# A change to a kernel

A Trainium2 kernel in raw Bass. Each change is traced through the code before it is run; then its result is given, and at the end why.

## The inputs

From the reference program:

~~~python
kernel_name = 'mk_xattn_ffn_d2_seqx_r8_1f18a5'
~~~

The reference program's inputs, by name, type and shape:

~~~text
x: float32 [8, 128, 128]
ctx_768: float32 [8, 128, 96]
L0_xattn_Wq: float32 [128, 128]
L0_xattn_bq: float32 [128]
L0_xattn_Wkv: float32 [256, 96]
L0_xattn_bkv: float32 [256]
L0_xattn_Wo: float32 [128, 128]
L0_xattn_bo: float32 [128]
L0_ffn_router_w: float32 [8, 128]
L0_ffn_expert_fc: float32 [8, 128, 512]
L0_ffn_expert_proj: float32 [8, 128, 512]
L1_xattn_Wq: float32 [128, 128]
L1_xattn_bq: float32 [128]
L1_xattn_Wk: float32 [96, 128]
L1_xattn_bk: float32 [128]
L1_xattn_Wv: float32 [96, 128]
L1_xattn_bv: float32 [128]
L1_xattn_Wo: float32 [128, 128]
L1_xattn_bo: float32 [128]
L1_ffn_Wg: float32 [128, 8]
L1_ffn_bg: float32 [8]
L1_ffn_W1: float32 [8, 128, 256]
L1_ffn_b1: float32 [8, 256]
L1_ffn_W2: float32 [8, 256, 128]
L1_ffn_b2: float32 [8, 128]
~~~

## The kernel

This version passes the check below. Parts that the changes do not touch are left out, as marked.

~~~python
# ... lines 1 to 6 stand in the diff
E = 8
F0, F1 = 4 * D, 2 * D
N = B * L
P = 128
C0, C1 = F0 // P, F1 // P
TILES = (N + E * (P - 1)) // P
XS_PARTS = [(0, 2), (2, 8), (8, TILES)]
# ... lines 14 to 25 stand in the diff
        out[name] = (at, at + n)
        at += n
    return out, at
A_AT, A_N = columns(A_COLS)
R_AT, R_N = columns(R_COLS)
def build(nc, x_in, ctx_in, wa_in, wr_in, fc_in, proj_in, w1_in, w2_in, b2_in, out):
    fp32, bf16, i32 = mybir.dt.float32, mybir.dt.bfloat16, mybir.dt.int32
    ALU, ACT, AX = mybir.AluOpType, mybir.ActivationFunctionType, mybir.AxisListType.X
    AXY = mybir.AxisListType.XY
# ... lines 35 to 37 left out
    with ctx:
        def sb(name, shape, dt=fp32):
            return ctx.enter_context(nc.sbuf_tensor(name, shape, dt))
        def sem(name):
            return ctx.enter_context(nc.semaphore(name))
        ident = sb("ident", [P, P])
# ... lines 44 to 52 stand in the diff
        upto = sb("upto", [P, E, E])
        tile_no = sb("tile_no", [P, TILES])
        wa = sb("wa", [P, A_N])
        wr = sb("wr", [P, R_N])
        ctxT = sb("ctxT", [DC, B * M])
        fc = sb("fc", [P, E, F0])
# ... lines 59 to 62 left out
        def wcol(layer, name):
            if layer == 0 and name in A_AT:
                lo, hi = A_AT[name]
                return wa[:, lo:hi]
            lo, hi = R_AT[name + str(layer) if name in ("wo", "bo") else name]
            return wr[:, lo:hi]
# ... lines 69 to 85 stand in the diff
        OT = sb("OT", [P, B, L])
        stats = sb("stats", [P, B, 6])
# ... lines 88 to 90 left out
        qk_sums = sb("qk_sums", [P, 16])
        ctxsum = sb("ctxsum", [DC, B])
        vmean = sb("vmean", [P, B])
        tn2 = sb("tn2", [P, 16])
        nan_rows = sb("nan_rows", [P, 1])
        nan_any = sb("nan_any", [P, 1], i32)
# ... lines 97 to 123 left out
        gates = sb("gates", [P, B, E])
        gT = sb("gT", [E, B, L])
# ... lines 126 to 132 stand in the diff
        dve_const = sem("dve_const")
        dve_chain, act_chain, pool_chain = sem("dve_chain"), sem("act_chain"), sem("pool_chain")
# ... lines 135 to 146 stand in the diff
            sem(n) for n in ("scattered", "xsT_ps", "xsT_sb", "fc_rdy", "h_ps", "h_relu", "h_sq", "yt_ps", "yt_sb"))
        lg1_ps, lg1_sub, lg1_exp, gates_rdy, gT_ps, gT_sb, b2_ps, b2_added = (
            sem(n) for n in ("lg1_ps", "lg1_sub", "lg1_exp", "gates_rdy", "gT_ps", "gT_sb", "b2_ps", "b2_added"))
        up_ps, hT_rdy, dn_ps, x_exp = (sem(n) for n in ("up_ps", "hT_rdy", "dn_ps", "x_exp"))
        s_out = sem("s_out")
        xs_in = [sem(f"xs_in{i}") for i in range(len(XS_PARTS))]
# ... lines 153 to 161 stand in the diff
            sp.dma_start(ctxT[:], ctx_in).then_inc(s_ctx, 16)
            sp.dma_start(wa[:, 0:A_FIRST], wa_in[:, 0:A_FIRST]).then_inc(s_wa, 16)
            sp.dma_start(wa[:, A_FIRST:A_N], wa_in[:, A_FIRST:A_N]).then_inc(s_wq, 16)
            sp.dma_start(wr[:], wr_in).then_inc(s_wr, 16)
            sp.dma_start(proj[:], proj_in).then_inc(s_fc, 16)
            sp.dma_start(b2[:], b2_in).then_inc(s_b2, 16)
            sp.dma_start(w1[:, 0, :], w1_in[0]).then_inc(s_w12[0], 16)
            sp.dma_start(w2[:, 0], w2_in[0]).then_inc(s_w12[0], 16)
            sp.dma_start(w1[:, 1, :], w1_in[1]).then_inc(s_w12[1], 16)
            sp.dma_start(w2[:, 1], w2_in[1]).then_inc(s_w12[1], 16)
# ... lines 172 to 194 stand in the diff
                sp.dma_start(w2[:, e % 2], w2_in[e]).then_inc(s_w12[e % 2], 16)
            for half in range(2):
                sp.wait_ge(x_exp, 2 * (E - 1) + half + 1)
                sp.dma_start(out.rearrange("(b t) d -> t b d", t=L)[:, 4 * half:4 * half + 4, :],
                             xr[:, 4 * half:4 * half + 4, :]).then_inc(s_out, 16)
            sp.wait_ge(s_out, 32)
        @block.gpsimd
        def _(pool):
            count = [0]
            def link(ins):
                count[0] += 1
                ins.then_inc(pool_chain, 1)
                pool.wait_ge(pool_chain, count[0])
# ... lines 208 to 211 left out
            nc.gpsimd.memset(zeros[:], 0.0).then_inc(pool_const, 1)
# ... lines 213 to 222 left out
            def rsqrt(k, half):
                pool.wait_ge(ln_var, 2 * k + half + 1)
                sl = slice(4 * half, 4 * half + 4)
                nc.gpsimd.tensor_tensor(rstd[:, sl], ve[:, sl], minus_half[:, sl], ALU.pow).then_inc(ln_rstd, 1)
            def add_bo(layer, k):
                pool.wait_ge(s_wr, 16)
                for half in range(2):
                    pool.wait_ge(ln_norm, 2 * k + half + 1)
                    sl = slice(4 * half, 4 * half + 4)
                    nc.gpsimd.tensor_tensor(xr[:, sl, :], xr[:, sl, :],
                                            wcol(layer, "bo").unsqueeze(1).to_broadcast([P, 4, D]),
                                            ALU.add).then_inc(bo_added, 1)
# ... lines 235 to 247 left out
            for b in range(B):
                pool.indirect_dma_start(yg[:, b, :], None, slots_y,
                                        bass.IndirectOffsetOnAxis(slot_i[:, b:b + 1], 0)).then_inc(gathered[b], 16)
                if b == 5:
# ... lines 252 to 258 stand in the diff
            act.dma_start(xr[:], x_in.rearrange("(b t) d -> t b d", t=L)).then_inc(s_x, 16)
            count = [0]
            def link(ins):
                count[0] += 1
                ins.then_inc(act_chain, 1)
                act.wait_ge(act_chain, count[0])
            def ln_evac(k):
                for half in range(2):
                    act.wait_ge(ln_tr, 2 * k + half + 1)
                    if k == 1 and half == 0:
                        act.wait_ge(q_ps, 8)
                    if k == 2 and half == 0:
                        act.wait_ge(lg_ps, 1)
# ... lines 272 to 333 stand in the diff
                expert = act.value_load(eid[0:1, t:t + 1], min_val=0, max_val=E - 1)
                if t >= 2:
# ... lines 336 to 342 stand in the diff
            fc_copy(1)
            for t in range(TILES):
                act.wait_ge(h_ps, t + 1)
                if t >= 2:
                    act.wait_ge(h_sq, t - 1)
                nc.scalar.activation(hr[:, t % 2, :], ps[:, t % 2, :], ACT.Relu).then_inc(h_relu, 1)
# ... lines 349 to 355 stand in the diff
            nc.scalar.activation(pr[:], lg[:], ACT.Exp, scale=1.0 / TEMP).then_inc(lg1_exp, 1)
            def gates_evac():
                act.wait_ge(gT_ps, 1)
                nc.scalar.activation(gT[:].rearrange("p b l -> p (b l)"), ps[0:E, 6:8, :].rearrange("p a n -> p (a n)"),
                                     ACT.Copy).then_inc(gT_sb, 1)
            for e in range(E):
                act.wait_ge(s_w12[e % 2], 32 * (e // 2 + 1))
                for half in range(2):
                    for c in range(C1):
# ... lines 365 to 367 left out
                        nc.scalar.activation(hT[:, half, c, :], ps[:, 2 * half + c, :], ACT.Gelu,
                                             bias=w1[:, e % 2, F1 + c:F1 + c + 1]).then_inc(hT_rdy, 1)
# ... lines 370 to 372 left out
        def _(dve):
            count = [0]
            def link(ins):
                count[0] += 1
                ins.then_inc(dve_chain, 1)
                dve.wait_ge(dve_chain, count[0])
            def ln_stats(k, half):
                bs = range(4 * half, 4 * half + 4)
                sl = slice(4 * half, 4 * half + 4)
# ... lines 382 to 387 left out
                nc.vector.tensor_scalar(ve[:, sl], mv[:, sl, 1], LN_EPS, None, ALU.add).then_inc(ln_var, 1)
# ... lines 389 to 398 left out
            def v_evac(layer, bank):
                dve.wait_ge(v_ps, layer + 1)
                src = ps[:, bank:bank + 2, :].rearrange("p k (q g x) -> p (k q) g x", g=4, x=16)
                dst = vaug[:].rearrange("p b (c j g) x -> p (b c) j g x", c=2, j=2)
                for j in range(2):
# ... lines 404 to 425 stand in the diff
                    link(nc.vector.reciprocal(rc[:, b % 2, :].rearrange("p (q j) -> p q j", j=2), t[:, :, 16:18]))
                    if layer * B + b >= 2:
                        dve.wait_ge(a_ps, layer * B + b - 1)
                    nc.vector.tensor_tensor(
                        att[:, b % 2, :].rearrange("p (q j d) -> p q j d", j=2, d=DH),
                        t[:, :, 0:16].rearrange("p q (j d) -> p q j d", d=DH),
                        rc[:, b % 2, :].rearrange("p (q j) -> p q j", j=2).unsqueeze(3).to_broadcast([P, 8, 2, DH]),
                        ALU.mult).then_inc(att_sb, 1)
                def ot(b):
                    dve.wait_ge(a_ps, BB(layer, b))
                    ins = nc.vector.tensor_scalar(OT[:, b, :], ps[:, 7, 256:384], wcol(layer, "bv"), None, ALU.add)
                    if layer == 1:
                        link(ins)
                        ins = nc.vector.copy_predicated(OT[:, b, :], nan_any[:, 0:1].to_broadcast([P, L]),
                                                        vmean[:, b:b + 1].to_broadcast([P, L]))
                    ins.then_inc(ot_sb, 1)
                def add_and_stats(half):
# ... lines 443 to 489 stand in the diff
                link(nc.vector.tensor_tensor(eq[:], eq[:], rank_down[:].unsqueeze(1).to_broadcast([P, B, E]), ALU.mult))
                link(nc.vector.tensor_reduce(lgm[:], eq[:], axis=AX, op=ALU.max))
                return nc.vector.tensor_tensor(onehot[:], eq[:], lgm[:].unsqueeze(2).to_broadcast([P, B, E]), ALU.is_equal)
            link(nc.vector.memset(vaug[:], 0.0))
            va = vaug[:].rearrange("p b (c j g) x -> p (b c) j g x", c=2, j=2)
# ... lines 495 to 526 stand in the diff
            first_max(lg, m1, oh).then_inc(oh_rdy, 1)
            dve.wait_ge(cum_ps, 1)
            link(nc.vector.tensor_scalar(tiles_i[:], ps[:, 7, 64:72], float(P - 1), None, ALU.add))
# ... lines 530 to 535 left out
            link(nc.vector.tensor_tensor(oh2[:], ps[:, 7, 0:64].rearrange("p (b e) -> p b e", e=E),
                                         base[:].unsqueeze(1).to_broadcast([P, B, E]), ALU.add))
            link(nc.vector.tensor_tensor(oh2[:], oh2[:], oh[:], ALU.mult))
            link(nc.vector.tensor_reduce(slot_f[:], oh2[:], axis=AX, op=ALU.add))
            nc.vector.tensor_copy(slot_i[:], slot_f[:]).then_inc(slot_rdy, 1)
            link(nc.vector.tensor_tensor(cmp[:], ends[:].unsqueeze(1).to_broadcast([P, TILES, E]),
# ... lines 542 to 548 stand in the diff
            def xsT_evac(t):
                dve.wait_ge(xsT_ps, t + 1)
# ... lines 551 to 553 left out
            def y_evac(t):
# ... lines 555 to 557 left out
                nc.vector.tensor_copy(ys[:, t % 2, :], ps[:, 3, 0:D]).then_inc(yt_sb, 1)
            xsT_evac(0)
            for t in range(TILES):
# ... lines 561 to 565 left out
                nc.vector.tensor_tensor(h2[:, t % 2, :], hr[:, t % 2, :], hr[:, t % 2, :], ALU.mult).then_inc(h_sq, 1)
# ... lines 567 to 569 left out
            for half in range(2):
                for b in range(4 * half, 4 * half + 4):
                    dve.wait_ge(gathered[b], 16)
                    ins = nc.vector.tensor_tensor(xr[:, b, :], xr[:, b, :], yg[:, b, :], ALU.add)
                link(ins)
# ... lines 575 to 581 stand in the diff
                                         wcol(1, "bg").unsqueeze(1).to_broadcast([P, B, E]), ALU.add))
            link(nc.vector.tensor_reduce(m1[:], lg[:], axis=AX, op=ALU.max))
            nc.vector.tensor_tensor(lg[:], lg[:], m1[:].unsqueeze(2).to_broadcast([P, B, E]), ALU.subtract).then_inc(lg1_sub, 1)
            dve.wait_ge(lg1_exp, 1)
            link(nc.vector.tensor_reduce(gsum[:], pr[:], axis=AX, op=ALU.add))
# ... lines 587 to 616 left out
        def _(pe):
            mm = nc.tensor.matmul
            def k_proj(layer, bank):
                for i in range(8):
                    half, k = i // 4, i % 4
                    if i >= 4:
                        pe.wait_ge(k_sb, 8 * layer + i - 3)
                    mm(ps[:, bank + k, :], wcol(layer, "wk")[0:DC, P * k:P * k + P],
                       ctxT[:, 512 * half:512 * half + 512], start=True, stop=True).then_inc(k_ps, 1)
# ... lines 626 to 630 left out
            def ln_transpose(k):
                for half in range(2):
                    pe.wait_ge(ln_norm, 2 * k + half + 1)
                    for i in range(4):
                        ins = nc.tensor.transpose(ps[:, 4 + half, 128 * i:128 * i + 128], xn[:, 4 * half + i, :], ident[:])
                    ins.then_inc(ln_tr, 1)
            def q_proj(layer):
                for i in range(8):
# ... lines 639 to 687 stand in the diff
                def a_transpose(b):
                    pe.wait_ge(att_sb, BB(layer, b))
# ... lines 690 to 729 stand in the diff
            pe.wait_ge(s_wa, 16)
            k_proj(0, 0)
            v_proj(0, 6)
# ... lines 733 to 742 stand in the diff
                if b % 4 == 0:
                    pe.wait_ge(ln_xT, 3 + b // 4)
                ins = mm(ps[:, 6, E * b:E * b + E], xT[:, L * b:L * b + L], wcol(0, "rw"), start=True, stop=True)
# ... lines 746 to 756 left out
            pe.wait_ge(k_sb, 16)
            v_proj(1, 6)
            def xs_transpose(t):
# ... lines 760 to 764 left out
                nc.tensor.transpose(ps[:, 2, 0:P], xs[:, t, :], ident[:]).then_inc(xsT_ps, 1)
# ... lines 766 to 792 left out
            down(TILES - 1)
# ... lines 794 to 801 stand in the diff
                if b % 4 == 0:
                    pe.wait_ge(ln_xT, 7 + b // 4)
                ins = mm(ps[:, 6, E * b:E * b + E], xT[:, L * b:L * b + L], wcol(1, "wg"), start=True, stop=True)
# ... lines 805 to 845 left out
def kernel(**inputs):
    import numpy as np
    import concourse.bacc as bacc
    from concourse.bass_utils import run_bass_kernel_spmd
    def get(name):
        return np.asarray(inputs[name])
    def rows(a):
# ... lines 853 to 880 stand in the diff
        ctxT=get("ctx_768").reshape(B * M, DC).T,
        wa=np.concatenate([layer0[n] for n in A_COLS], axis=1),
        wr=np.concatenate([rest[n] for n in R_COLS], axis=1),
        fc=get("L0_ffn_expert_fc").transpose(1, 0, 2),
        proj=get("L0_ffn_expert_proj").reshape(E, D, C0, P).transpose(3, 0, 2, 1),
# ... lines 886 to 897 left out
~~~

## The check

Each version is built for the chip and then run in the instruction-level simulator with its race detector on. The run must end, and the outputs must be finite and agree with the reference within bounds. A version can fail by a data race, a semaphore race, a deadlock, NaN or inf, wrong values, a read of memory that it has not written, or a refusal by the build. The simulator fills memory that was never written with NaN and refuses most reads of bytes that still belong to an earlier tile.

## Change 1, to the kernel above

~~~diff
--- before.py
+++ after.py
@@ -1,6 +1,7 @@
 import concourse.bass as bass
 from concourse import mybir
 from contextlib import ExitStack
+import math
 B, L, D = 8, 128, 128
 M, DC = 128, 96
 H, DH = 16, 8
@@ -14,12 +15,19 @@
 SCALE = float(DH) ** -0.5
 CLAMP = 10000.0 / SCALE
 TEMP = 5.0
+LAG = 5
+VLAG = LAG + 1
+STEPS = 2 * B + LAG + 3
+PTR = 8
+TRR = 4
+FLOOR = 2.0 ** -96
+FLOOR_SHIFT = -CLAMP + 96 * math.log(2.0) / SCALE
 GATE_EPS = 1e-9
 LN_EPS = 1e-5
-A_COLS = dict(wk=512, wv=128, bk=4, bkl=4, bv=1, bq=4, bql=4, wq=512)
-R_COLS = dict(wo0=128, bo0=128, rw=8, wk=512, wv=128, wq=512, bq=4, bql=4, bk=4, bkl=4, bv=1, wo1=128, bo1=128,
+A_COLS = dict(wk=512, wv=128, bk=4, bv=1, bq=4, wq=512)
+R_COLS = dict(wo0=128, bo0=128, rw=8, wk=512, wv=128, wq=512, bq=4, bk=4, bv=1, wo1=128, bo1=128,
               wg=8, bg=8)
-A_FIRST = 512 + 128 + 4 + 4 + 1
+A_FIRST = 512 + 128 + 4 + 1
 def columns(sizes):
     at, out = 0, {}
     for name, n in sizes.items():
@@ -44,9 +52,8 @@
         ones_bf = sb("ones_bf", [P, P], bf16)
         ones = sb("ones", [P, P])
         before = sb("before", [P, P], bf16)
-        head_rows = sb("head_rows", [P, 4])
-        lo_q = sb("lo_q", [P, 1])
-        lo_k = sb("lo_k", [P, 1])
+        shift_row = sb("shift_row", [P, 1])
+        bk4 = sb("bk4", [P, 2, 4])
         zeros = sb("zeros", [P, D])
         minus_half = sb("minus_half", [P, B])
         rank_down = sb("rank_down", [P, E])
@@ -69,17 +76,14 @@
         xr = sb("xr", [P, B, D])
         xn = sb("xn", [P, B, D])
         xT = sb("xT", [P, N])
-        f32r = mybir.dt.float32r
-        qk4 = sb("qk4", [P, 4, N], f32r)
-        k4 = [fc[:].rearrange("p e f -> p (e f)").rearrange("p (k n) -> p k n", k=4).bitcast(f32r), qk4]
-        split = sb("split", [P, 2, 512], f32r)
-        kmask = sb("kmask", [P, 4, B, 4, M], f32r)
+        q4 = sb("q4", [P, 4, N])
+        k4 = sb("k4", [P, 4, N])
         vaug = sb("vaug", [P, B, H, 32])
         work = sb("work", [P, 4096])
         work2 = sb("work2", [P, 2048])
-        S_sb = work[:].rearrange("p (b u n) -> p b u n", b=2, u=2)
         mx = sb("mx", [P, B, H])
-        PT = work2[:].rearrange("p (k n) -> p k n", k=4)
+        mT = sb("mT", [H, TRR, L])
+        PT = sb("PT", [P, PTR, 512])
         osb = sb("osb", [P, 2, 256])
         rc = sb("rc", [P, 2, H])
         att = sb("att", [P, 2, D])
@@ -126,7 +130,6 @@
         hT = work2[:].rearrange("p (h c n) -> p h c n", h=2, c=C1)
         ps = ctx.enter_context(nc.psum_tensor("ps", [P, 8, 512], fp32))
         s_x, s_ctx, s_wa, s_wq, s_wr = sem("s_x"), sem("s_ctx"), sem("s_wa"), sem("s_wq"), sem("s_wr")
-        qk_hi = sem("qk_hi")
         s_fc, s_b2, s_zero = sem("s_fc"), sem("s_b2"), sem("s_zero")
         s_w12 = [sem("s_w12_0"), sem("s_w12_1")]
         pool_const = sem("pool_const")
@@ -135,12 +138,13 @@
         ln_var, ln_rstd, ln_norm, ln_tr, ln_xT = (sem(n) for n in ("ln_var", "ln_rstd", "ln_norm", "ln_tr", "ln_xT"))
         bo_added = sem("bo_added")
         k_ps, k_sb, v_ps, v_sb, q_ps, q_sb = (sem(n) for n in ("k_ps", "k_sb", "v_ps", "v_sb", "q_ps", "q_sb"))
-        kmask_dve, kmask_act, kmask_dma = sem("kmask_dve"), sem("kmask_act"), sem("kmask_dma")
-        guard_in, guard_cnt, guard_tot = (
-            sem(n) for n in ("guard_in", "guard_cnt", "guard_tot"))
-        s_ps, s_sub, p_rdy, pt_ps, pt_sb, o_ps, o_sb, t_ps, att_sb, a_ps, ot_sb, y_ps, x_attn = (
-            sem(n) for n in ("s_ps", "s_sub", "p_rdy", "pt_ps", "pt_sb", "o_ps", "o_sb", "t_ps", "att_sb",
-                             "a_ps", "ot_sb", "y_ps", "x_attn"))
+        guard_in, guard_cnt, guard_tot, guard_done = (
+            sem(n) for n in ("guard_in", "guard_cnt", "guard_tot", "guard_done"))
+        s_ps, s_top, top_clip, m_ps, m_sb = (sem(n) for n in ("s_ps", "s_top", "top_clip", "m_ps", "m_sb"))
+        t_row = [sem(f"t_row{i}") for i in range(TRR)]
+        st_ps, p_exp, p_clamp = sem("st_ps"), sem("p_exp"), sem("p_clamp")
+        o_ps, o_sb, t_ps, att_sb, a_ps, ot_sb, y_ps = (
+            sem(n) for n in ("o_ps", "o_sb", "t_ps", "att_sb", "a_ps", "ot_sb", "y_ps"))
         lg_ps, oh_rdy, cum_ps, slot_rdy, eid_rdy = (
             sem(n) for n in ("lg_ps", "oh_rdy", "cum_ps", "slot_rdy", "eid_rdy"))
         scattered, xsT_ps, xsT_sb, fc_rdy, h_ps, h_relu, h_sq, yt_ps, yt_sb = (
@@ -153,9 +157,9 @@
         y_out = [sem(f"y_out{i}") for i in range(2)]
         gathered = [sem(f"gathered{b}") for b in range(B)]
         CONSTS = 6
-        BU = lambda l, b, u: (l * B + b) * 2 + u + 1
-        BK = lambda l, b, k: (l * B + b) * 4 + k + 1
+        SB = lambda l, j: 4 * B * l + j + 1
         BB = lambda l, b: l * B + b + 1
+        y_bank = lambda half: (4 * B + half) % 3
         block = ctx.enter_context(nc.Block())
         @block.sync
         def _(sp):
@@ -172,23 +176,21 @@
             sp.wait_ge(pool_const, CONSTS)
             sp.dma_start(slots_x.rearrange("(t p) d -> p t d", p=P),
                          zeros[:].unsqueeze(1).to_broadcast([P, TILES, D])).then_inc(s_zero, 16)
-            sp.wait_ge(kmask_dve, 2)
-            sp.wait_ge(kmask_act, 2)
             sp.dma_start(fc[:], fc_in).then_inc(s_fc, 16)
+            def shift_rows(layer):
+                for b in range(B):
+                    sp.wait_ge(m_sb, BB(layer, b))
+                    for k in range(4):
+                        sp.dma_start(q4[DH:P:32, k, L * b:L * b + L],
+                                     mT[4 * k:4 * k + 4, b % TRR, :]).then_inc(t_row[b % TRR], 16)
+            shift_rows(0)
             sp.wait_ge(scattered, 16 * B)
             for i, (lo, hi) in enumerate(XS_PARTS):
                 sp.dma_start(xs[:, lo:hi, :], slots_x.rearrange("(t p) d -> p t d", p=P)[:, lo:hi, :]).then_inc(xs_in[i], 16)
-            sp.wait_ge(k_sb, 16)
-            sp.wait_ge(s_ps, BU(0, B - 1, 1))
-            def keys_in(i):
-                sp.dma_start(kmask[DH * i:DH * (i + 1), :, :, i % 4, :].rearrange("p k b m -> p (k b) m").bitcast(fp32),
-                             k4[1][DH * i:DH * (i + 1), :, :].rearrange("p k (b m) -> p (k b) m", m=M).bitcast(fp32))\
-                    .then_inc(kmask_dma, 16)
-            keys_in(H - 1)
             for t in range(TILES):
-                keys_in(t)
                 sp.wait_ge(yt_sb, t + 1)
                 sp.dma_start(slots_y[t * P:(t + 1) * P, :], ys[:, t % 2, :]).then_inc(y_out[t % 2], 16)
+            shift_rows(1)
             for e in range(2, E):
                 sp.wait_ge(dn_ps, 2 * (e - 1))
                 sp.dma_start(w1[:, e % 2, :], w1_in[e]).then_inc(s_w12[e % 2], 16)
@@ -252,7 +254,11 @@
                     rsqrt(2, 0)
             rsqrt(2, 1)
             add_bo(1, 2)
-            rsqrt(3, 0)
+            for j in range(4 * B):
+                if j == 4 * B - 4:
+                    rsqrt(3, 0)
+                pool.wait_ge(p_exp, SB(1, j))
+                nc.gpsimd.tensor_scalar(PT[:, j % PTR, :], PT[:, j % PTR, :], 1.0, FLOOR, ALU.min, ALU.max).then_inc(p_clamp, 1)
             rsqrt(3, 1)
         @block.scalar
         def _(act):
@@ -272,62 +278,50 @@
                     if k == 3 and half == 0:
                         act.wait_ge(q_ps, 16)
                     nc.scalar.activation(xT[:, 512 * half:512 * half + 512], ps[:, 4 + half, :], ACT.Copy).then_inc(ln_xT, 1)
-            def hi_parts(layer, is_k, bank):
-                produced = k_ps if is_k else q_ps
-                mask, bias = (lo_k, wcol(layer, "bkl")) if is_k else (lo_q, wcol(layer, "bql"))
+            def heads_evac(layer, is_k, bank=0):
+                made, done = (k_ps, k_sb) if is_k else (q_ps, q_sb)
+                bias = bk4[:, layer, :] if is_k else wcol(layer, "bq")
+                dst = k4 if is_k else q4
                 for i in range(8):
-                    act.wait_ge(produced, 8 * layer + i + 1)
-                    n = 16 * layer + (0 if is_k else 8) + i
-                    if n >= 2:
-                        of_q, before_layer, at = (n - 2) // 8 % 2, (n - 2) // 16, (n - 2) % 8
-                        act.wait_ge(q_sb if of_q else k_sb, 8 * before_layer + at + 1)
-                    nc.scalar.activation(split[:, n % 2, :], ps[:, bank + i % 4, :], ACT.Identity,
-                                         scale=mask[:, 0:1], bias=bias[:, i % 4:i % 4 + 1],
-                                         accum_out=qk_sums[:, n % 16:n % 16 + 1]).then_inc(qk_hi, 1)
+                    act.wait_ge(made, 8 * layer + i + 1)
+                    half, k = i // 4, i % 4
+                    at = i if is_k else 8 + i
+                    from_bank = bank + k if is_k else i
+                    nc.scalar.activation(dst[:, k, 512 * half:512 * half + 512], ps[:, from_bank, :], ACT.Identity,
+                                         bias=bias[:, k:k + 1],
+                                         accum_out=qk_sums[:, at:at + 1] if layer else None).then_inc(done, 1)
             def attention(layer):
-                def exp(b, u):
-                    act.wait_ge(s_sub, BU(layer, b, u))
-                    z = S_sb[:, b % 2, u, :]
-                    if layer == 0:
-                        nc.scalar.activation(z, z, ACT.Exp, scale=SCALE).then_inc(p_rdy, 1)
-                    else:
-                        link(nc.scalar.activation(z, z, ACT.Relu, scale=-1.0))
-                        nc.scalar.activation(z, z, ACT.Exp, scale=-SCALE).then_inc(p_rdy, 1)
-                def pt_evac(b, k):
-                    act.wait_ge(pt_ps, BK(layer, b, k))
-                    if layer + b > 0:
-                        act.wait_ge(o_ps, 4 * (layer * B + b - 1) + k + 1)
-                    nc.scalar.activation(PT[:, k, :], ps[:, 4 + k % 2, :], ACT.Copy).then_inc(pt_sb, 1)
+                def exp(j):
+                    act.wait_ge(st_ps, SB(layer, j))
+                    if SB(layer, j) > PTR:
+                        act.wait_ge(o_ps, SB(layer, j) - PTR)
+                    nc.scalar.activation(PT[:, j % PTR, :], ps[:, 3 + j % 3, :], ACT.Exp, scale=SCALE).then_inc(p_exp, 1)
+                def top_evac(b):
+                    act.wait_ge(m_ps, BB(layer, b))
+                    if BB(layer, b) > TRR:
+                        act.wait_ge(t_row[b % TRR], 64 * ((BB(layer, b) - 1) // TRR))
+                    nc.scalar.activation(mT[:, b % TRR, :], ps[0:H, 7, 384:512], ACT.Copy).then_inc(m_sb, 1)
                 def o_evac(b):
-                    act.wait_ge(o_ps, 4 * (layer * B + b) + 4)
+                    act.wait_ge(o_ps, SB(layer, 4 * b + 3))
                     if layer * B + b >= 2:
                         act.wait_ge(t_ps, layer * B + b - 1)
                     nc.scalar.activation(osb[:, b % 2, :], ps[:, 6, 0:256], ACT.Copy).then_inc(o_sb, 1)
-                exp(0, 0)
-                exp(0, 1)
-                for b in range(B):
-                    for u in range(2):
-                        pt_evac(b, 2 * u)
-                        pt_evac(b, 2 * u + 1)
-                        if b + 1 < B:
-                            exp(b + 1, u)
-                    o_evac(b)
+                for n in range(STEPS):
+                    m = n - LAG
+                    if 0 <= m < 2 * B:
+                        exp(2 * m)
+                    if n % 2 == 0 and 2 <= n <= 2 * B:
+                        top_evac(n // 2 - 1)
+                    if 0 <= m < 2 * B:
+                        exp(2 * m + 1)
+                    b, last = divmod(n - VLAG, 2)
+                    if last and 0 <= b < B:
+                        o_evac(b)
             act.wait_ge(s_wa, 16)
             act.wait_ge(dve_const, 1)
-            hi_parts(0, True, 0)
+            heads_evac(0, True, 0)
             ln_evac(0)
-            for half in range(2):
-                act.wait_ge(k_sb, 4 * half + 4)
-                for k in range(4):
-                    for g in range(2, 4):
-                        ins = nc.scalar.activation(kmask[:, k, 4 * half:4 * half + 4, g, :],
-                                                   k4[0][:, k, 512 * half:512 * half + 512].bitcast(fp32)
-                                                   .rearrange("p (b m) -> p b m", m=M),
-                                                   ACT.Copy, scale=head_rows[:, g:g + 1])
-                ins.then_inc(kmask_act, 1)
-                if half == 0:
-                    act.wait_ge(s_wq, 16)
-                    hi_parts(0, False, 0)
+            heads_evac(0, False)
             attention(0)
             ln_evac(1)
             def fc_copy(t):
@@ -336,7 +330,7 @@
                     act.wait_ge(h_ps, t - 1)
                 nc.scalar.activation(fcb[:, t % 2, :], fc[:, bass.ds(expert, 1), :].rearrange("p a f -> p (a f)"),
                                      ACT.Copy).then_inc(fc_rdy, 1)
-            hi_parts(1, True, 4)
+            heads_evac(1, True, 4)
             act.wait_ge(eid_rdy, 1)
             act.wait_ge(s_fc, 32)
             fc_copy(0)
@@ -349,7 +343,7 @@
                 if t + 2 < TILES:
                     fc_copy(t + 2)
             ln_evac(2)
-            hi_parts(1, False, 0)
+            heads_evac(1, False)
             attention(1)
             ln_evac(3)
             act.wait_ge(lg1_sub, 1)
@@ -404,22 +398,15 @@
                     ins = nc.vector.tensor_copy(dst[:, :, j, :, 8 * j:8 * j + 8], src[:, :, :, 8 * j:8 * j + 8])
                 ins.then_inc(v_sb, 1)
             def attention(layer):
-                def scores(b, u):
-                    dve.wait_ge(s_ps, BU(layer, b, u))
-                    s = ps[:, 2 * u:2 * u + 2, :].rearrange("p k (h m) -> p (k h) m", m=M)
-                    top = mx[:, b, 8 * u:8 * u + 8]
-                    link(nc.vector.tensor_reduce(top, s, axis=AX, op=ALU.max))
-                    if layer == 1:
-                        link(nc.vector.tensor_scalar(top, top, -CLAMP, CLAMP, ALU.max, ALU.min))
-                    if b >= 2:
-                        dve.wait_ge(pt_ps, BK(layer, b - 2, 2 * u + 1))
-                    z = S_sb[:, b % 2, u, :].rearrange("p (h m) -> p h m", m=M)
-                    topb = top.unsqueeze(2).to_broadcast([P, 8, M])
-                    if layer == 0:
-                        ins = nc.vector.tensor_tensor(z, s, topb, ALU.subtract)
-                    else:
-                        ins = nc.vector.scalar_tensor_tensor(z, s, -CLAMP, topb, ALU.max, ALU.subtract)
-                    ins.then_inc(s_sub, 1)
+                def tops(j):
+                    dve.wait_ge(s_ps, SB(layer, j))
+                    b, g = divmod(j, 4)
+                    nc.vector.tensor_reduce(mx[:, b, g:H:4], ps[:, j % 3, :].rearrange("p (k m) -> p k m", m=M),
+                                            axis=AX, op=ALU.max).then_inc(s_top, 1)
+                def clip_tops(b):
+                    dve.wait_ge(s_top, SB(layer, 4 * b + 3))
+                    link(nc.vector.tensor_scalar(mx[:, b, :], mx[:, b, :], -CLAMP, CLAMP, ALU.max, ALU.min))
+                    nc.vector.tensor_scalar(mx[:, b, :], mx[:, b, :], FLOOR_SHIFT, None, ALU.max).then_inc(top_clip, 1)
                 def norm(b):
                     dve.wait_ge(t_ps, BB(layer, b))
                     t = ps[:, 7, 0:256].rearrange("p (q x) -> p q x", x=32)
@@ -443,47 +430,35 @@
                     dve.wait_ge(y_ps, 2 * layer + half + 1)
                     dve.wait_ge(bo_added, 2 * layer + half + 1)
                     sl = slice(4 * half, 4 * half + 4)
-                    link(nc.vector.tensor_tensor(xr[:, sl, :], ps[:, half, :].rearrange("p (b d) -> p b d", b=4),
+                    link(nc.vector.tensor_tensor(xr[:, sl, :], ps[:, y_bank(half), :].rearrange("p (b d) -> p b d", b=4),
                                                  xr[:, sl, :], ALU.add))
                     ln_stats(2 * layer + 1, half)
-                scores(0, 0)
-                scores(0, 1)
-                if layer == 1:
-                    guard()
-                for b in range(B + 1):
-                    if b + 1 < B:
-                        scores(b + 1, 0)
-                    if b > 0:
-                        norm(b - 1)
-                    if b + 1 < B:
-                        scores(b + 1, 1)
-                    if b > 0:
-                        ot(b - 1)
-                    if b == B - 1:
+                for n in range(STEPS):
+                    if n < 2 * B:
+                        tops(2 * n)
+                        tops(2 * n + 1)
+                    if layer == 1 and n == 1:
+                        guard()
+                    b, odd = divmod(n, 2)
+                    if layer == 1 and odd and b < B:
+                        clip_tops(b)
+                    if not odd and VLAG + 2 <= n <= VLAG + 2 * B:
+                        norm((n - VLAG - 2) // 2)
+                    if odd and VLAG + 3 <= n <= VLAG + 1 + 2 * B:
+                        ot((n - VLAG - 3) // 2)
+                    if n == VLAG + 11:
                         add_and_stats(0)
                 ln_normalise(2 * layer + 1, 0)
                 add_and_stats(1)
                 ln_normalise(2 * layer + 1, 1)
             def guard():
+                dve.wait_ge(q_sb, 16)
                 link(nc.vector.tensor_tensor(tn2[:], qk_sums[:], qk_sums[:], ALU.not_equal))
                 nc.vector.tensor_reduce(nan_rows[:], tn2[:], axis=AX, op=ALU.add).then_inc(guard_cnt, 1)
                 dve.wait_ge(guard_tot, 1)
                 nc.vector.tensor_scalar(vmean[:], ps[:, 7, B:2 * B], 1.0 / M, wcol(1, "bv"), ALU.mult, ALU.add)
-                link(nc.vector.tensor_scalar(nan_any[:], ps[:, 7, 16:17], 0.5, None, ALU.is_gt))
-            def parts(layer, is_k, bank):
-                bias = wcol(layer, "bk" if is_k else "bq")
-                dst = k4[layer] if is_k else qk4
-                for i in range(8):
-                    n = 16 * layer + (0 if is_k else 8) + i
-                    dve.wait_ge(qk_hi, n + 1)
-                    if n == 24:
-                        dve.wait_ge(kmask_dma, 16 * H)
-                    if n == 16:
-                        dve.wait_ge(s_ps, BU(0, B - 1, 1))
-                    half, k = i // 4, i % 4
-                    nc.vector.scalar_tensor_tensor(dst[:, k, 512 * half:512 * half + 512], ps[:, bank + k, :],
-                                                   bias[:, k:k + 1], split[:, n % 2, :].bitcast(fp32),
-                                                   ALU.add, ALU.subtract).then_inc(k_sb if is_k else q_sb, 1)
+                nc.vector.tensor_scalar(nan_any[:], ps[:, 7, 16:17], 0.5, None, ALU.is_gt).then_inc(guard_done, 1)
+                dve.wait_ge(guard_done, 1)
             def first_max(src, top, onehot):
                 link(nc.vector.tensor_reduce(top[:], src[:], axis=AX, op=ALU.max))
                 link(nc.vector.tensor_tensor(eq[:], src[:], top[:].unsqueeze(2).to_broadcast([P, B, E]), ALU.is_equal))
@@ -495,32 +470,18 @@
             for j in range(2):
                 nc.vector.memset(va[:, :, j, :, 16 + j:17 + j], 1.0)
             dve.wait_ge(pool_const, 1)
-            nc.vector.tensor_reduce(head_rows[:], ident[:].rearrange("p (t g d) -> p g t d", t=4, g=4), axis=AXY,
-                                    op=ALU.add)
-            nc.vector.tensor_reduce(lo_q[:], ident[:, 64:128], axis=AX, op=ALU.add)
-            nc.vector.tensor_reduce(lo_k[:], ident[:].rearrange("p (a t r) -> p t a r", a=2, t=2)[:, 1], axis=AXY,
-                                    op=ALU.add).then_inc(dve_const, 1)
-            dve.wait_ge(dve_const, 1)
+            link(nc.vector.tensor_reduce(shift_row[:], ident[:, DH:P:32], axis=AX, op=ALU.add))
+            dve.wait_ge(s_wa, 16)
+            nc.vector.tensor_scalar(bk4[:, 0, :], wcol(0, "bk"), shift_row[:, 0:1], None, ALU.subtract).then_inc(dve_const, 1)
             dve.wait_ge(s_x, 16)
             ln_stats(0, 0)
             ln_stats(0, 1)
             dve.wait_ge(s_wa, 16)
-            parts(0, True, 0)
             ln_normalise(0, 0)
             ln_normalise(0, 1)
-            for half in range(2):
-                for k in range(4):
-                    for g in range(2):
-                        ins = nc.vector.tensor_scalar(kmask[:, k, 4 * half:4 * half + 4, g, :],
-                                                      k4[0][:, k, 512 * half:512 * half + 512].bitcast(fp32)
-                                                      .rearrange("p (b m) -> p b m", m=M),
-                                                      head_rows[:, g:g + 1], None, ALU.mult)
-                ins.then_inc(kmask_dve, 1)
-                if half == 0:
-                    v_evac(0, 6)
-                    dve.wait_ge(s_wq, 16)
-                    parts(0, False, 0)
-            dve.wait_ge(s_wa, 16)
+            dve.wait_ge(s_wr, 16)
+            nc.vector.tensor_scalar(bk4[:, 1, :], wcol(1, "bk"), shift_row[:, 0:1], None, ALU.subtract).then_inc(dve_const, 1)
+            v_evac(0, 6)
             attention(0)
             dve.wait_ge(lg_ps, 1)
             link(nc.vector.tensor_copy(lg[:], ps[:, 6, 0:64].rearrange("p (b e) -> p b e", e=E)))
@@ -542,7 +503,6 @@
                                          tile_no[:].unsqueeze(2).to_broadcast([P, TILES, E]), ALU.is_le))
             link(nc.vector.tensor_reduce(eid_f[:], cmp[:], axis=AX, op=ALU.add))
             nc.vector.tensor_scalar(eid[:], eid_f[:], float(E - 1), None, ALU.min).then_inc(eid_rdy, 1)
-            parts(1, True, 4)
             v_evac(1, 6)
             nc.vector.tensor_reduce(ctxsum[:], ctxT[:].rearrange("p (b m) -> p b m", m=M), axis=AX,
                                     op=ALU.add).then_inc(guard_in, 1)
@@ -575,7 +535,6 @@
                 ln_stats(2, half)
             ln_normalise(2, 0)
             ln_normalise(2, 1)
-            parts(1, False, 0)
             attention(1)
             dve.wait_ge(lg1_ps, 1)
             link(nc.vector.tensor_tensor(lg[:], ps[:, 6, 0:64].rearrange("p (b e) -> p b e", e=E),
@@ -639,49 +598,68 @@
                     half, k = i // 4, i % 4
                     if k == 0:
                         pe.wait_ge(ln_xT, 4 * layer + half + 1)
-                    if i >= 4:
-                        pe.wait_ge(q_sb, 8 * layer + i - 3)
-                    mm(ps[:, k, :], wcol(layer, "wq")[:, P * k:P * k + P], xT[:, 512 * half:512 * half + 512],
+                    mm(ps[:, i, :], wcol(layer, "wq")[:, P * k:P * k + P], xT[:, 512 * half:512 * half + 512],
                        start=True, stop=True).then_inc(q_ps, 1)
             def attention(layer):
-                def scores(b, u):
-                    if b % 4 == 0 and u == 0:
-                        pe.wait_ge(q_sb, 8 * layer + 4 * (b // 4) + 4)
-                        if layer == 0:
-                            pe.wait_ge(kmask_dve, b // 4 + 1)
-                            pe.wait_ge(kmask_act, b // 4 + 1)
-                    if b > 0:
-                        pe.wait_ge(s_sub, BU(layer, b - 1, u))
-                    for i in range(2):
-                        k = 2 * u + i
-                        ins = mm(ps[:, k, :], qk4[:, k, L * b:L * b + L],
-                                 kmask[:, k, b, :, :].rearrange("p g m -> p (g m)"), start=True, stop=True)
-                    ins.then_inc(s_ps, 1)
-                def p_transpose(b, k):
-                    pe.wait_ge(p_rdy, BU(layer, b, k // 2))
-                    if b > 0 or k >= 2:
-                        pe.wait_ge(pt_sb, BK(layer, b, k) - 2)
-                    for g in range(4):
-                        at = 512 * (k % 2) + 128 * g
-                        ins = nc.tensor.transpose(ps[:, 4 + k % 2, 128 * g:128 * g + 128],
-                                                  S_sb[:, b % 2, k // 2, at:at + 128], ident[:])
-                    ins.then_inc(pt_ps, 1)
-                def values(b, k):
-                    pe.wait_ge(pt_sb, BK(layer, b, k))
-                    if b == 0 and k == 0:
-                        pe.wait_ge(v_sb, layer + 1)
-                    if b > 0 and k == 0:
-                        pe.wait_ge(o_sb, layer * B + b)
-                    c, j = k // 2, k % 2
-                    for g in range(4):
-                        ins = mm(ps[32 * g:32 * g + 32, 6, 128 * c:128 * c + 128], vaug[:, b, 4 * k + g, :],
-                                 PT[:, k, 128 * g:128 * g + 128], start=(j == 0), stop=(j == 1),
-                                 tile_position=(0, 32 * g))
+                def scores(n):
+                    b, u = divmod(n, 2)
+                    if u == 0 and b % 4 == 0:
+                        pe.wait_ge(q_sb, 8 * layer + b + 4)
+                    if n >= 1:
+                        pe.wait_ge(s_top, SB(layer, 2 * n - 2))
+                def scores_t(m):
+                    b, u = divmod(m, 2)
+                    if u == 0:
+                        pe.wait_ge(t_row[b % TRR], 64 * ((BB(layer, b) - 1) // TRR + 1))
+                    if m >= 1:
+                        pe.wait_ge(p_exp, SB(layer, 2 * m - 2))
+                def score(n, i, k):
+                    b, u = divmod(n, 2)
+                    r = 32 * (2 * u + i)
+                    ins = mm(ps[:, (2 * n + i) % 3, P * k:P * k + P], q4[r:r + DH, k, L * b:L * b + L],
+                             k4[r:r + DH, k, M * b:M * b + M], start=True, stop=True, tile_position=(r, 0))
+                    if k == 3:
+                        ins.then_inc(s_ps, 1)
+                def score_t(m, i, k):
+                    b, u = divmod(m, 2)
+                    r = 32 * (2 * u + i)
+                    ins = mm(ps[:, 3 + (2 * m + i) % 3, P * k:P * k + P], k4[r:r + DH + 1, k, M * b:M * b + M],
+                             q4[r:r + DH + 1, k, L * b:L * b + L], start=True, stop=True, tile_position=(r, 0))
+                    if k == 3:
+                        ins.then_inc(st_ps, 1)
+                def top_transpose(b):
+                    if layer == 0:
+                        pe.wait_ge(s_top, SB(layer, 4 * b + 3))
+                    else:
+                        pe.wait_ge(top_clip, b + 1)
+                    at = b - 4
+                    if b == 0:
+                        pe.wait_ge(q_sb, 8 * layer + 8)
+                    if at >= 0:
+                        pe.wait_ge(ot_sb, BB(layer, at))
+                    elif b > 0:
+                        pe.wait_ge(m_sb, BB(layer, b - 1))
+                    nc.tensor.transpose(ps[0:H, 7, 384:512], mx[:, b, :], ident[:]).then_inc(m_ps, 1)
+                def values(j):
+                    b, g = divmod(j, 4)
+                    c, first = g // 2, g % 2 == 0
+                    pe.wait_ge(p_exp if layer == 0 else p_clamp, SB(0, j))
+                    if g == 0:
+                        if b == 0:
+                            pe.wait_ge(v_sb, layer + 1)
+                        else:
+                            pe.wait_ge(o_sb, BB(layer, b - 1))
+                    for k in range(4):
+                        ins = mm(ps[32 * k:32 * k + 32, 6, 128 * c:128 * c + 128], vaug[:, b, 4 * g + k, :],
+                                 PT[:, j % PTR, 128 * k:128 * k + 128], start=first, stop=not first,
+                                 tile_position=(0, 32 * k))
                     ins.then_inc(o_ps, 1)
                 def o_transpose(b):
                     pe.wait_ge(o_sb, BB(layer, b))
-                    if layer * B + b > 0:
-                        pe.wait_ge(ot_sb, layer * B + b)
+                    if b + 4 <= B:
+                        pe.wait_ge(m_sb, BB(layer, b + 3))
+                    if b > 0:
+                        pe.wait_ge(ot_sb, BB(layer, b - 1))
                     for c in range(2):
                         ins = nc.tensor.transpose(ps[:, 7, 128 * c:128 * c + 128], osb[:, b % 2, 128 * c:128 * c + 128], ident[:])
                     ins.then_inc(t_ps, 1)
@@ -690,40 +668,44 @@
                     nc.tensor.transpose(ps[:, 7, 256:384], att[:, b % 2, :], ident[:]).then_inc(a_ps, 1)
                 def out_proj(half):
                     pe.wait_ge(s_wr, 16)
-                    pe.wait_ge(s_sub, BU(layer, B - 1, 0))
+                    pe.wait_ge(s_top, SB(layer, 4 * B - 3 + half))
                     pe.wait_ge(ot_sb, BB(layer, 4 * half + 3))
                     for i in range(4):
-                        ins = mm(ps[:, half, 128 * i:128 * i + 128], OT[:, 4 * half + i, :], wcol(layer, "wo"),
+                        ins = mm(ps[:, y_bank(half), 128 * i:128 * i + 128], OT[:, 4 * half + i, :], wcol(layer, "wo"),
                                  start=True, stop=True)
                     ins.then_inc(y_ps, 1)
-                scores(0, 0)
-                scores(0, 1)
-                if layer == 1:
-                    pe.wait_ge(guard_in, 1)
-                    mm(ps[:, 7, B:2 * B], wcol(1, "wv")[0:DC, :], ctxsum[:], start=True, stop=True)
-                    pe.wait_ge(guard_cnt, 1)
-                    mm(ps[:, 7, 16:17], ones[:], nan_rows[:], start=True, stop=True).then_inc(guard_tot, 1)
-                for b in range(B + 1):
-                    if b + 1 < B:
-                        scores(b + 1, 0)
-                    if b < B:
-                        p_transpose(b, 0)
-                        p_transpose(b, 1)
-                        values(b, 0)
-                    if b + 1 < B:
-                        scores(b + 1, 1)
-                    if b > 0:
-                        o_transpose(b - 1)
-                    if b < B:
-                        p_transpose(b, 2)
-                        values(b, 1)
-                        p_transpose(b, 3)
-                        values(b, 2)
-                    if b > 0:
-                        a_transpose(b - 1)
-                    if b < B:
-                        values(b, 3)
-                    if b == B - 1:
+                for n in range(STEPS):
+                    m = n - LAG
+                    if n < 2 * B:
+                        scores(n)
+                    if 0 <= m < 2 * B:
+                        scores_t(m)
+                    for k in range(4):
+                        for i in range(2):
+                            if n < 2 * B:
+                                score(n, i, k)
+                        for i in range(2):
+                            if 0 <= m < 2 * B:
+                                score_t(m, i, k)
+                    if layer == 1 and n == 1:
+                        pe.wait_ge(q_sb, 16)
+                        pe.wait_ge(guard_in, 1)
+                        mm(ps[:, 7, B:2 * B], wcol(1, "wv")[0:DC, :], ctxsum[:], start=True, stop=True)
+                        pe.wait_ge(guard_cnt, 1)
+                        mm(ps[:, 7, 16:17], ones[:], nan_rows[:], start=True, stop=True).then_inc(guard_tot, 1)
+                    odd = n % 2
+                    if odd and VLAG + 3 <= n <= VLAG + 1 + 2 * B:
+                        a_transpose((n - VLAG - 3) // 2)
+                    if not odd and 2 <= n <= 2 * B:
+                        if layer == 1 and n == 2:
+                            pe.wait_ge(guard_done, 1)
+                        top_transpose(n // 2 - 1)
+                    if 0 <= n - VLAG < 2 * B:
+                        values(2 * (n - VLAG))
+                        values(2 * (n - VLAG) + 1)
+                    if not odd and VLAG + 2 <= n <= VLAG + 2 * B:
+                        o_transpose((n - VLAG - 2) // 2)
+                    if n == VLAG + 10:
                         out_proj(0)
                 out_proj(1)
             pe.wait_ge(s_ctx, 16)
@@ -733,10 +715,9 @@
             pe.wait_ge(pool_const, CONSTS)
             ln_transpose(0)
             pe.wait_ge(k_sb, 8)
+            pe.wait_ge(v_sb, 1)
             pe.wait_ge(s_wq, 16)
             q_proj(0)
-            pe.wait_ge(v_sb, 1)
-            pe.wait_ge(q_sb, 8)
             attention(0)
             ln_transpose(1)
             for b in range(B):
@@ -794,8 +775,6 @@
             pe.wait_ge(v_sb, 2)
             ln_transpose(2)
             q_proj(1)
-            pe.wait_ge(kmask_dma, 16 * H)
-            pe.wait_ge(q_sb, 16)
             attention(1)
             ln_transpose(3)
             for b in range(B):
@@ -853,28 +832,28 @@
         out = np.zeros((P, a.shape[1]), a.dtype)
         out[:a.shape[0]] = a
         return out
-    def quads(a):
-        a = a.reshape(a.shape[0], 4, 1, 32)
-        return np.broadcast_to(a, (a.shape[0], 4, 4, 32)).reshape(a.shape[0], 512)
-    def bias4(a, rows_of=(0, 1, 2, 3)):
+    def spaced(a):
+        out = np.zeros((a.shape[0], 4, 4, 32), a.dtype)
+        out[..., 0:DH] = a.reshape(a.shape[0], 4, 4, DH)
+        return out.reshape(a.shape[0], 512)
+    def bias4(a):
         out = np.zeros((4, 32, 4), a.dtype)
-        for t in rows_of:
-            out[t] = a.reshape(4, 32).T
+        out[:, 0:DH, :] = a.reshape(4, 4, DH).transpose(1, 2, 0)
         return out.reshape(P, 4)
     def spread(a):
         return np.broadcast_to(a[None, :], (P, a.shape[0]))
-    vperm = np.array([DH * (8 * c + 4 * j + g) + d for c in range(2) for g in range(4) for j in range(2) for d in range(DH)])
+    vperm = np.array([DH * (4 * k + 2 * c + j) + d for c in range(2) for k in range(4) for j in range(2) for d in range(DH)])
     kv = get("L0_xattn_Wkv").reshape(H, 2, DH, DC)
     bkv = get("L0_xattn_bkv").reshape(H, 2, DH)
     layer0 = dict(
-        wk=quads(rows(kv[:, 0].reshape(D, DC).T)), wv=rows(kv[:, 1].reshape(D, DC)[vperm].T),
-        wq=quads(get("L0_xattn_Wq").T), bq=bias4(get("L0_xattn_bq")), bql=bias4(get("L0_xattn_bq"), (2, 3)),
-        bk=bias4(bkv[:, 0].reshape(D)), bkl=bias4(bkv[:, 0].reshape(D), (1, 3)), bv=bkv[:, 1].reshape(D)[vperm][:, None])
+        wk=spaced(rows(kv[:, 0].reshape(D, DC).T)), wv=rows(kv[:, 1].reshape(D, DC)[vperm].T),
+        wq=spaced(get("L0_xattn_Wq").T), bq=bias4(get("L0_xattn_bq")),
+        bk=bias4(bkv[:, 0].reshape(D)), bv=bkv[:, 1].reshape(D)[vperm][:, None])
     rest = dict(
         wo0=get("L0_xattn_Wo").T[vperm], bo0=spread(get("L0_xattn_bo")), rw=get("L0_ffn_router_w").T,
-        wk=quads(rows(get("L1_xattn_Wk"))), wv=rows(get("L1_xattn_Wv")[:, vperm]), wq=quads(get("L1_xattn_Wq")),
-        bq=bias4(get("L1_xattn_bq")), bql=bias4(get("L1_xattn_bq"), (2, 3)),
-        bk=bias4(get("L1_xattn_bk")), bkl=bias4(get("L1_xattn_bk"), (1, 3)), bv=get("L1_xattn_bv")[vperm][:, None],
+        wk=spaced(rows(get("L1_xattn_Wk"))), wv=rows(get("L1_xattn_Wv")[:, vperm]), wq=spaced(get("L1_xattn_Wq")),
+        bq=bias4(get("L1_xattn_bq")),
+        bk=bias4(get("L1_xattn_bk")), bv=get("L1_xattn_bv")[vperm][:, None],
         wo1=get("L1_xattn_Wo")[vperm], bo1=spread(get("L1_xattn_bo")), wg=get("L1_ffn_Wg"), bg=spread(get("L1_ffn_bg")))
     arrays = dict(
         x=get("x").reshape(N, D),
~~~

### Trace

1. Hunks in order.
- Header: LAG=5, VLAG=6, STEPS=24, PTR=8, TRR=4, FLOOR; bkl/bql leave the columns; A_FIRST=645.
- Buffers: `head_rows`, `lo_*`, `split`, `kmask` go; `shift_row`, `bk4`, `k4`, `mT` and `PT` arrive; `qk4` becomes `q4`.
- Semaphores: `s_sub`, `p_rdy`, `pt_*`, `kmask_*`, `qk_hi` go; `s_top`, `top_clip`, `m_ps`, `m_sb`, `t_row[4]`, `st_ps`, `p_exp`, `p_clamp`, `guard_done` arrive.
- SP: `shift_rows` writes rows 8, 40, 72, 104 of `q4`; `keys_in` goes.
- Pool: 32 clamps on `PT`, with `rsqrt(3, 0)` among them.
- ACT: `heads_evac`, `exp`, `top_evac`, `o_evac` in 24 steps.
- DVE: `tops`, `clip_tops`, a changed guard, `bk4`; `parts` goes.
- PE: `q_proj` uses banks 0-7; scores use banks 0-2, transposed scores 3-5, values 6, transposes 7.
- Host: `spaced`, `bias4`, `vperm`.

2. Columns and space. wk+wv+bk+bv = 512+128+4+1 = 645, so `wq` and `bq` lie in the second piece. `heads_evac(0, False)` reads `bq` only after `act.wait_ge(made, ...)`, and PE issued those matmuls after `pe.wait_ge(s_wq, 16)`. `kmask` frees 64 KiB; `k4`, `PT` and `mT` take 16+16+2 KiB, so space shrinks. `k4` no longer lies in `fc`, so the early load of `fc` overwrites nothing.

3. Shift row. `ident[:, DH:P:32]` sums to 1 on partitions 8, 40, 72, 104. `bk4` is then 0-1 = -1 there, because `bias4` and `spaced` leave those rows zero. `score_t` takes 9 rows, so the ninth product is -top. Is `bk4[:, 1, :]` finished when ACT reads it with only `dve_const` 1 waited for? DVE writes it before `attention(0)`, and ACT's `ln_evac(1)` depends on later DVE completions. VectorE is strict FIFO by the Trainium skill's TensorE page, and those later increments carry it. The layer 0 half has `dve_const` 1.

4. Head mapping. j=4b+g and r=32g; chunk k holds head 4k+g. `tops` writes `mx[:, b, g:H:4]`, so column g+4k. `mT[4 * k:4 * k + 4]` goes to partitions 8+32g: the same head. `vaug` index 4g+k receives head 4k+g, since `vperm` runs (c,k,j,d) with head 4k+2c+j and `v_evac` stores at 8c+4j+k. Output columns are in the same order as `wo` and `bv`. In bank 6, g=0 starts and g=1 adds in block c=0; g=2 starts c=1 only after c=0 is complete, so clearing bits harms nothing.

5. `q_proj` on eight banks. Layer 0: banks 0-3 by `k_sb` 8, 4-5 by `ln_xT` (2 before i=4), 6-7 by `v_sb` 1. Layer 1: `v_sb` 2 closes 6-7, `ln_xT` 6 closes 4-5; printed FFN readers use banks 0, 1 and 3, drained before the normalised x exists, and bank 2 is evacuated on DVE earlier. First scores wait `q_sb` 4 (or 12), covering banks 0-3; `top_transpose(0)` waits 8 (or 16) before bank 7 or, at n=5, banks 3-5.

6. Score banks. At n=1, j=2,3 use banks 2,0; wait `s_top` 1 frees j=0. At n=7, j=14,15 use banks 2,0; the wait is 13, so j=11,12 are read. At n=15, banks 0,1 wait for j=27,28. `score_t` has the same arithmetic with `p_exp`. Could two row tiles write one bank together, which the Trainium skill's PSUM page warns of? One j has one r, the pair i=0,1 has different banks, and n with m=n-5 uses disjoint banks and the other two row groups. Bank reuse is behind a reader's wait.

7. Output projection. `y_bank` gives 2 and 0. Last users are j=29 and j=30; waits SB(29) and SB(30) match. `out_proj(0)` at n=16 comes after all scores, and `ot(3)` is at n=15.

8. Bank 7. `top_transpose(b)` at n=2b+2, `o_transpose(b)` at 2b+8, `a_transpose(b)` at 2b+9. For b=4, n=10: it waits `ot_sb` 1, and `o_transpose(0)` had waited `m_sb` 4. For `o_transpose(4)`, n=16: `m_sb` 8 and `ot_sb` 4. For b=5..7 no top remains. While ACT reads tops, can DVE read the same bank? `norm(b)` needs `t_ps`, which PE raises after `m_sb` b+4, and `top_transpose(b+4)` needs `ot(b)`. No overlap. The layer 1 guard reads the bank before `guard_done`, which PE awaits at n=2; PE's guard matmuls waited `q_sb` 16.

9. `t_row`. Each b adds 4*16=64. PE waits 64 for b=0, 128 for b=4, 192 for layer 1 b=0. Two batches on one semaphore could fill one another's count; `top_evac(4)` waits for 64 before b=4's DMAs can follow, and layer 1 b=0 waits 128. The same waits protect `mT`. Rows in `q4` are written after `q_sb` 8 reached PE, then `m_ps`, `m_sb`, SP. `score` reads only rows r..r+7. The destination's partition step of 32 is in dim 0 of a DMA, not a compute operand.

10. `PT` ring. `exp(8)` waits `o_ps` 1, `exp(31)` 24; layer 1 `exp(0)` waits 25. Layer 1 values wait `p_clamp` j+1, counted from zero since only layer 1 clamps: SB(0, j) is right. The exp that reuses a slot follows `o_ps`, hence the clamp too.

11. Deadlock. At n=16 PE runs values 20,21, `o_transpose(4)` and `out_proj(0)`. DVE at n=17 needs `a_ps` 5, issued by PE early in n=17, then makes `ln_var` 7. Pool waits for it at j=28, needed only by PE n=20. ACT n=2b+2 matches PE's top step; `scores_t` for b comes at 2b+5, and SP needs only `m_sb`. ACT `exp(j)` at n=5+j/2 needs values j-8, issued at 2+j/2. SP reaches `shift_rows(1)` after the last `yt_sb`, before which attention(1) has no need of it. The last steps are `ot(7)` at n=23 and values to n=21, within 24. In the guard, PE step 1 issues s_ps 3 and 4 before waiting `guard_cnt`, so DVE gets there. Closed.

12. Values. In layer 1, exp is clamped to [2^-96, 1] and the top to [-CLAMP, CLAMP], then raised to FLOOR_SHIFT. A row wholly at -CLAMP gives 2^-96 everywhere, a uniform softmax. For ordinary scores the floor is negligible. `qk_sums` has all 16 columns written before `dve.wait_ge(q_sb, 16)` passes. The Pool operation has SBUF operands and two constants.

13. Left out: PE lines around `k_proj(1, ...)`, which keep `k_sb` 16 and gate bank 7; `k_sb` still counts 8 per layer, now from ACT, which reads after `k_ps`. `k4` is overwritten only after ACT saw the last `st_ps`.

14. Weighing: no fault is found. The riskiest new access is the DMA of tops into `q4` rows read by `score_t`; it closes with `pe.wait_ge(t_row[b % TRR], 64 * ((BB(layer, b) - 1) // TRR + 1))`. Residual doubt lies in the build's view of 8- and 9-row tiles and in the left-out lines. The forecast is a pass.

Verdict before the run: it passes the check (chance of passing: 84 in 100).

### Result

The version passed the check. It also gave the right result on a Trainium2 chip.

## Why change 1 passed

A near version failed with a data race:

~~~text
RaceCondition: Single-core race (core 0)
READ(qk_sums) without proper synchronization with prior op WRITE(qk_sums) which is Activation instruction #114, but this READ is only synchronized with Activation instructions through #113.
Prior Instruction I-865 : ACT Activation wait:S[q_ps]>=13 out=[dt.float32@q4_set+512:[[4096, 128], [1, 512]], dt.float32@qk_sums_set+12:[[16, 128], [1, 1]]] in=[dt.float32@ps_set+2048:[[4096, 128], [1, 512]], dt.float32@wr_set+1416:[[1697, 128], [1, 1]], 1, 0] func=ActivationFunctionType.Identity  update:S[q_sb]++1
[cut]
~~~

From that version to this one:

~~~diff
--- before.py
+++ after.py
@@ -453,4 +453,5 @@
                 ln_normalise(2 * layer + 1, 1)
             def guard():
+                dve.wait_ge(q_sb, 16)
                 link(nc.vector.tensor_tensor(tn2[:], qk_sums[:], qk_sums[:], ALU.not_equal))
                 nc.vector.tensor_reduce(nan_rows[:], tn2[:], axis=AX, op=ALU.add).then_inc(guard_cnt, 1)
~~~

The place that the near version breaks is `guard()` in layer 1. DVE compares all 16 columns of `qk_sums`; ACT fills columns 8 to 15 in `heads_evac(1, False)`, one per `q_sb` increment, up to 16. `dve.wait_ge(q_sb, 16)` keeps the read behind the last write.

Without it, DVE enters the guard after `tops(2)` and `tops(3)`. These follow PE scores whose only `q_sb` wait is `8 * layer + b + 4` = 12. PE's own `q_sb` 16 wait comes after those scores, so it does not help DVE. The near version's message fits exactly: the unordered write has `wait:S[q_ps]>=13` and `qk_sums_set+12`, which is i=4 of the query pass, the first one past 12. ACT is ordered "through #113", and #114 is that write.

The kernel before the change needed no such line. DVE itself ran `parts(1, False, 0)`, which waited for `qk_hi` up to 32 before `attention(1)`. The change moves this work to ACT and removes those waits.

The rule comes from the code and the message: a cross-engine read needs a wait reaching the last write. The Trainium skill says that engines run in parallel and synchronise only through semaphores. The near version on a chip: not run.

The trace in hindsight. The forecast was right. Step 12 decided it: all 16 columns of `qk_sums` are written before `dve.wait_ge(q_sb, 16)` passes. The trace did not say that only 12 is otherwise guaranteed, and it ranked the DMA into `q4` as riskier.

Step 11 has two false counts, both for layer 1. "needs `a_ps` 5" beside `ln_var` 7: `BB(1, 4)` is 13. "issues s_ps 3 and 4": `SB(1, 2)` and `SB(1, 3)` are 35 and 36. The order argued there still holds.

Step 13, and step 5 for the FFN banks, rested partly on left-out lines. The pass settles the build's acceptance of 8- and 9-row tiles; the chip result supports the same.

To carry over. When a change takes work off an engine, the waits in that work go too. List every buffer that those waits also ordered for later reads on that engine (here the `accum_out` sums, which ACT wrote before the change as well) and check that each reader's waits reach the last increment, not merely the one that lets the first scores start.
